# A change to a kernel

A Trainium2 kernel in raw Bass. Each change is traced through the code before it is run; then its result is given, and at the end why.

## The inputs

From the reference program:

~~~python
kernel_name = 'mk_seq_postln_d1_jaxref_r4_7acbf6'
~~~

The reference program's inputs, by name, type and shape:

~~~text
L0_attn_x: float32 [8, 1024, 256]
L0_attn_norm_w: float32 [256]
L0_attn_W_in: float32 [1024, 256]
L0_attn_conv_w: float32 [512, 1, 4]
L0_attn_conv_b: float32 [512]
L0_attn_W_dt: float32 [512, 512]
L0_attn_b_dt: float32 [512]
L0_attn_W_B: float32 [16, 512]
L0_attn_W_C: float32 [16, 512]
L0_attn_A_log: float32 [512, 16]
L0_attn_D_param: float32 [512]
L0_attn_W_out: float32 [256, 512]
L0_attn_residual_scale: float32 []
L0_ffn_w_router: float32 [256, 8]
L0_ffn_w1: float32 [8, 256, 1024]
L0_ffn_b1: float32 [8, 1024]
L0_ffn_w2: float32 [8, 1024, 256]
L0_ffn_b2: float32 [8, 256]
~~~

## The kernel

This version passes the check below. Parts that the changes do not touch are left out, as marked.

~~~python
import numpy as np
import concourse.bass as bass
from concourse import mybir
from contextlib import ExitStack
F32 = mybir.dt.float32
I32 = mybir.dt.int32
U32 = mybir.dt.uint32
ALU = mybir.AluOpType
ACT = mybir.ActivationFunctionType
AX = mybir.AxisListType
B, L, DM, DI, NS = 8, 1024, 256, 512, 16
E, HF, CAP = 8, 1024, 768
T = 20
NB = 52
LP = NB * T
NC = 2 * NB
NQ = 2 * NC
CH = 704
def ok(j):
    return 0 <= j < NB
class Router:
    def __init__(self, RB, IO):
        self.lg = RB[:, 0:512].rearrange("p (j e) -> p j e", e=8)
        self.p = RB[:, 512:1024].rearrange("p (j e) -> p j e", e=8)
        self.vl = RB[:, 1024:2048].rearrange("p (n j e) -> p n j e", n=2, e=8)
        self.oh = RB[:, 2048:3072].rearrange("p (n j e) -> p n j e", n=2, e=8)
        self.mm = RB[:, 3072:3584].rearrange("p (e j) -> p e j", e=8)
        self.r = RB[:, 3584:3776].rearrange("p (n j) -> p n j", n=3)
        self.pk = RB[:, 3776:3904].rearrange("p (n j) -> p n j", n=2)
        self.ek = RB[:, 3904:4032].rearrange("p (n j) -> p n j", n=2)
        self.io = IO
class Part:
    def __init__(self, rt, lo, hi):
        def tok(t):
            return t[:, 8 * lo:8 * hi]
        self.shape = [128, 8 * (hi - lo), 8]
        self.lg, self.p = tok(rt.lg), tok(rt.p)
        self.top, self.sum = tok(rt.r[:, 0]), tok(rt.r[:, 1])
        self.vl, self.oh = [tok(rt.vl[:, n]) for n in range(2)], [tok(rt.oh[:, n]) for n in range(2)]
        self.pk, self.ek = [tok(rt.pk[:, n]) for n in range(2)], [tok(rt.ek[:, n]) for n in range(2)]
        self.mm = rt.mm.rearrange("p e (b j) -> p j b e", j=8)[:, lo:hi]
        self.io = rt.io.unsqueeze(1).to_broadcast(self.shape)
    def each(self, t):
        return t.unsqueeze(2).to_broadcast(self.shape)
def logits_less_top(eng, t, done, k):
    eng.tensor_reduce(t.top, t.lg, AX.X, ALU.max).then_inc(done, 1)
    eng.wait_ge(done, k + 1)
    eng.tensor_tensor(t.p, t.lg, t.each(t.top), ALU.subtract).then_inc(done, 1)
def probabilities(eng, t, done, k):
    eng.tensor_reduce(t.sum, t.p, AX.X, ALU.add).then_inc(done, 1)
    eng.wait_ge(done, k + 1)
    eng.reciprocal(t.sum, t.sum).then_inc(done, 1)
    eng.wait_ge(done, k + 2)
    eng.tensor_tensor(t.p, t.p, t.each(t.sum), ALU.mult).then_inc(done, 1)
# ... lines 55 to 68 left out
def both_choices(eng, t, done, k):
    eng.wait_ge(done, k)
    oh0, oh1 = [t.oh[n].rearrange("p (j b) e -> p j b e", b=8) for n in range(2)]
    eng.tensor_tensor(t.mm, oh0, oh1, ALU.add).then_inc(done, 1)
EARLY = 7
def ssm_phase(nc, d, YA, X2d, LGd, Bd, Cd, RB, IOE):
    ctx = ExitStack()
    with ctx:
        def sb(name, shape, dt=F32):
            return ctx.enter_context(nc.sbuf_tensor(name, shape, dt))
        def sem(name):
            return ctx.enter_context(nc.semaphore(name))
        DA = sb("DA", [128, 4, 8, 4, 16, 11])
        H = sb("H", [128, 3, 4, CH])
        BB = sb("BB", [128, 2, 16, 4, 10])
        CB = sb("CB", [128, 2, 16, 4, 10])
        WIN = RB[:, 0:2048].rearrange("p (k n) -> p k n", k=2)
        WDT = RB[:, 2048:4096].rearrange("p (k n) -> p k n", k=4)
        WBC = sb("WBC", [128, 4, 64])
        WO = sb("WO", [128, 4, 256])
        WR = sb("WR", [128, 2, 8])
        ID = sb("ID", [128, 128])
        MEAN = sb("MEAN", [128, 128])
        CD = sb("CD", [128, 4, 4, 128])
        SM = sb("SM", [128, 96])
        AS = SM[:, 0:64].rearrange("p (a n) -> p a n", a=4)
        CW = SM[:, 64:80].rearrange("p (a k) -> p a k", a=4)
        PV = SM[:, 80:92].rearrange("p (k a) -> p k a", k=3)
        NW = SM[:, 92:94]
        SC = SM[:, 94:96]
        CST = sb("CST", [128, 4])
        XT = sb("XT", [128, 2, 2, 160])
        XN = sb("XN", [128, 2, 2, 160])
        RST = sb("RST", [128, 160])
        XB = sb("XB", [128, 4, 8, 23])
        TA = sb("TA", [128, 4, 8, 20])
        TB = sb("TB", [128, 4, 8, 20])
        XC = sb("XC", [128, 2, 4, 8, 20])
        DX = sb("DX", [128, 2, 4, 8, 21])
        DT = sb("DT", [128, 2, 4, 8, 20])
        SG = sb("SG", [128, 2, 4, 8, 21])
        Z = sb("Z", [128, 4, 8, 20])
        BS = sb("BS", [16, 2, 8, 10])
        CS = sb("CS", [64, 4, 8, 10])
        XR = sb("XR", [80, 2, 256])
        VV = sb("VV", [80, 2, 256])
        BN = sb("BN", [80, 2, 6])
        MVR = sb("MVR", [80, 2, 2])
        NM = sb("NME", [80, 2])
        SD = sb("SD", [80, 2])
        X2T = sb("X2T", [128, 4, 80])
        LGS = sb("LGS", [80, 2, 2, 8])
        SQ = sb("SQ", [128, 4, 64])
        SN = sb("SN", [128, 2, 4])
        HALF = sb("HALF", [128, 4])
        FC = sb("FC", [128, 2, 4])
        CAR = sb("CAR", [128, 4, 64])
        PM = ctx.enter_context(nc.psum_tensor("PM", [128, 2048], F32))
        PAZ = ctx.enter_context(nc.psum_tensor("PAZ", [128, 1024], F32))
        PA, PZ = PAZ[:, 0:512], PAZ[:, 512:1024]
        BOTH = PAZ[:].rearrange("p (m n) -> p m n", m=2)[:, :, 0:320]
        YB = [ctx.enter_context(nc.psum_tensor(f"YB{i}", [128, 512], F32)) for i in range(2)]
        s_small, s_wload, s_pre, s_prea = sem("small"), sem("wload"), sem("pre"), sem("prea")
        s_xt = [sem("xt0"), sem("xt1")]
        s_bd = [sem("bd0"), sem("bd1")]
        s_cd = [sem("cd0"), sem("cd1")]
        s_bb = [sem(f"bb{n}") for n in range(2)]
        s_cb = [sem(f"cb{n}") for n in range(2)]
        s_xr, s_x2d, s_ya = sem("xr"), sem("x2d"), sem("ya")
        s_lgd = [sem("lgd0"), sem("lgd1")]
        s_sq, s_ms, s_root, s_rs, s_xb, s_th, s_ex = (
            sem("sq"), sem("ms"), sem("root"), sem("rs"), sem("xb"), sem("th"), sem("ex"))
        s_bcs, s_ln, s_dth, s_tg, s_z64, s_da, s_x2t, s_hsq = (
            sem("bcs"), sem("sp"), sem("dth"), sem("tg"), sem("z64"), sem("da"), sem("x2t"), sem("hsq"))
        s_halo, s_sgh, s_dx, s_dxh, s_hc, s_slot = sem("halo"), sem("sgh"), sem("dx"), sem("dxh"), sem("hc"), sem("slot")
        s_min, s_dt, s_xn, s_pow, s_fac, s_car = (
            sem("min"), sem("dt"), sem("xn"), sem("pow"), sem("fac"), sem("car"))
        s_ve, s_sd, s_x2 = sem("ve"), sem("sd"), sem("x2")
        s_br, s_ssum, s_cv, s_gt, s_dtp = sem("br"), sem("ssum"), sem("cv"), sem("gt"), sem("dtp")
        s_nrm, s_ys, s_op, s_tr, s_lg = sem("nrm"), sem("ys"), sem("op"), sem("tr"), sem("lg")
        s_xc, s_u, s_sg, s_m1, s_ca, s_scan, s_red = (
            sem("xc"), sem("u"), sem("sg"), sem("m1"), sem("ca"), sem("scan"), sem("red"))
        s_z, s_v, s_bn, s_mv, s_lgs = sem("z"), sem("v"), sem("bn"), sem("mv"), sem("lgs")
        s_el, s_er, s_ee = sem("el"), sem("er"), sem("ee")
        early = Part(Router(RB, IOE), 0, EARLY)
        KD = 0.5 / (0.0495 + 1e-8)
        PRE_C, PRE_CV, PRE_W, N_PRE = 9, 27, 29, 35
        loads = [
            (WIN, d["w_in"].rearrange("(a p) n -> p a n", p=128)),
            (WDT, d["w_dt"].rearrange("(a p) n -> p a n", p=128)),
            (WBC[:], d["w_bc"].rearrange("(a p) n -> p a n", p=128)),
            (WO[:], d["w_out"].rearrange("(a p) n -> p a n", p=128)),
            (WR[:], d["w_router"].rearrange("(a p) n -> p a n", p=128)),
        ]
        W_ALL = 16 * len(loads)
        def cols(c):
            return 11 if c < NC - 1 else 1 + (L - 1) % 10
        def rows(c):
            return min(10, cols(c))
        def decays(c, g):
            return DA[:, c % 4, 4 * g:4 * g + 4].rearrange("p b a n t -> p b (a n t)")[:, :, 0:64 * cols(c)]
        def U(c):
            return PM[:, 320 * (c % 2):320 * (c % 2) + 320].rearrange("p (a b t) -> p a b t", a=4, b=8)
        def DBX(u):
            return PM[:, 640 + CH * (u % 2):640 + CH * (u % 2) + CH]
        def YP(q):
            return YB[q % 2][:, 0:160]
        def NP(q):
            return YB[1 - q % 2][:, 256:320]
        def two(j):
            return 32 * (j // 2 + 1)
        def one(j):
            return 16 * (j // 2 + 1)
        users_pa = [
            (3, s_ms, lambda j: j + 1),
            (2, s_xb, lambda j: j + 1),
            (2, s_xc, lambda j: j + 1),
            (2, s_ex, lambda j: 4 * j + 2),
            (-2, s_x2t, lambda j: j + 1),
            (1, s_sg, lambda j: j + 1),
            (-2, s_lgs, lambda j: j + 1),
        ]
        MS, BR0, CV0, DT1, TR, GT1, LG = range(7)
        users_pz = [
            (2, s_xb, lambda j: j + 1),
            (2, s_xc, lambda j: j + 1),
            (2, s_bcs, lambda j: 4 * j + 4),
            (-1, s_v, lambda j: j + 1),
            (1, s_sg, lambda j: j + 1),
        ]
        BR1, CV1, DT0, OP, GT0 = range(5)
        def wait_free(eng, users, i, k):
            for n in range(1, 3 * len(users)):
                w, m = i + (k - n) // len(users), (k - n) % len(users)
                ahead, done, value = users[m]
                if ok(w + ahead):
                    eng.wait_ge(done, value(w + ahead))
                    return
        def parts(j):
            lo, hi = max(T * j - 10, 0), min(T * j + 10, L)
            cut = min(hi, (lo // 128 + 1) * 128)
            return [(l, h, l - (T * j - 10)) for l, h in ((lo, cut), (cut, hi)) if h > l]
        def lg_written(eng, j):
            for k in (j - 1, j):
                if ok(k):
                    eng.wait_ge(s_lgd[k % 2], 16 * 4 * sum(len(parts(m)) for m in range(k % 2, k + 1, 2)))
        def lg_out(eng, j):
            eng.wait_ge(s_lgs, j + 1)
            for b in range(4):
                for l, h, r in parts(j):
                    eng.dma_start(LGd[l % 128:l % 128 + h - l, 8 * (l // 128) + b:8 * (l // 128) + b + 5:4, :],
                                  LGS[20 * b + r:20 * b + r + h - l, j % 2]).then_inc(s_lgd[j % 2], 16)
        def sync_program(eng):
            eng.dma_start(SM[:], d["small"]).then_inc(s_small, 16)
            eng.dma_start(XT[:, 0], d["xT"][0]).then_inc(s_xt[0], 16)
            eng.dma_start(ID[:], d["ident"]).then_inc(s_small, 16)
            eng.dma_start(IOE, d["consts"][:, 448:456]).then_inc(s_el, 16)
            for i in range(-4, NB + 3):
                for s in range(16):
                    r, u = s // 4, s % 4
                    q = 4 * i + r
                    if s == 0 and ok(i + 4) and i + 4 > 0:
                        j = i + 4
                        if j >= 2:
                            eng.wait_ge(s_xn, j - 1)
                        eng.dma_start(XT[:, j % 2], d["xT"][j]).then_inc(s_xt[j % 2], 16)
                    if u == 0 and 0 <= q + 1 < NQ:
                        p = q + 1
                        c, g = p // 2, p % 2
                        eng.wait_ge(s_bd[(c // 2) % 2], two(c // 2))
                        if p >= 2:
                            eng.wait_ge(s_m1, 4 * (p - 2) + 4)
                        eng.dma_start(BB[:, p % 2].rearrange("p n b t -> p (n b t)"),
                                      Bd[c, g].rearrange("n e -> (n e)").partition_broadcast(128)
                                      ).then_inc(s_bb[p % 2], 16)
                    if u == 1 and 0 <= q + 1 < NQ:
                        p = q + 1
                        c, g = p // 2, p % 2
                        eng.wait_ge(s_cd[(c // 2) % 2], two(c // 2))
                        if p >= 2:
                            eng.wait_ge(s_hc, 4 * (p - 2) + 4)
                        eng.dma_start(CB[:, p % 2].rearrange("p n b t -> p (n b t)"),
                                      Cd[c, g].rearrange("n e -> (n e)").partition_broadcast(128)
                                      ).then_inc(s_cb[p % 2], 16)
                    if s == 1 and ok(i - 3) and i - 3 < NB - 1:
# ... lines 254 to 259 left out
                    if s == 2 and ok(i - 2):
                        j = i - 2
                        eng.wait_ge(s_x2, 2 * (j + 1))
                        for to, done in ((X2d, s_x2d), (YA, s_ya)):
                            for b in range(4):
                                eng.dma_start(to.rearrange("(g b r) n -> b r g n", g=2, b=4)[b, T * j:T * j + T],
                                              VV[20 * b:20 * b + 20]).then_inc(done, 16)
                    if s == 11 and ok(i + 2):
                        j = i + 2
# ... lines 269 to 280 left out
                    if s == 14 and ok(i):
                        if i > 0:
                            eng.wait_ge(s_v, i)
                        for b in range(4):
                            eng.dma_start(XR[20 * b:20 * b + 20],
# ... lines 286 to 292 left out
        def scalar_program(eng):
# ... lines 294 to 301 left out
            DUE = [0, 3, 3, 10, 12, 18, 19, 27, 35, 41, 43, 50, 56, 56, 58, 64, 64]
            def exp_a(j, n):
                c = 2 * j + n // 2
                v = decays(c, n % 2).rearrange("p b (a t) -> p b a t", t=cols(c))[:, :, :, 1:cols(c)]
                eng.activation(v, v, ACT.Exp, scale=16.0).then_inc(s_da, 1)
            def last_tanh(n0, n1):
                j, c = NB - 1, NC - 1
                k = cols(c)
                for n in range(n0, n1):
                    a, m = n // 16, n % 16
                    eng.activation(
                        DA[:, c % 4].rearrange("p b a n t -> p b (a n t)")[:, :, 0:64 * k].rearrange(
                            "p b (a n t) -> p b a n t", a=4, n=16)[:, :, a, m, 1:k],
                        DT[:, j % 2, a, :, 10:9 + k], ACT.Tanh, scale=AS[:, a, m:m + 1]).then_inc(s_z64, 1)
            for i in range(-4, NB + 3):
                for s in range(16):
                    q = 4 * i + s // 4
                    if s % 4 == 0 and 1 <= q <= NQ - 2:
                        eng.wait_ge(s_scan, 4 * q)
                        if q >= 2:
                            eng.wait_ge(s_nrm, q - 1)
                        eng.activation(SQ[:], H[:, (q - 1) % 3].rearrange(
                            "p u (a t) -> p u a t", t=11)[:, :, :, 10], ACT.Square).then_inc(s_hsq, 1)
                    if s == 0 and ok(i + 3):
# ... lines 326 to 446 left out
        def vector_program(eng):
            eng.memset(MEAN[:], 1.0 / 256).then_inc(s_pre, 1)
            eng.memset(HALF[:], -0.5).then_inc(s_pre, 1)
            for col, val in enumerate((1e-6, 1e-5, -0.0505 * KD, 1.0)):
# ... lines 451 to 471 left out
            eng.wait_ge(s_pre, N_PRE - 1)
            eng.tensor_scalar(WO[:], WO[:], SC[:, 0:1], None, ALU.mult).then_inc(s_pre, 1)
            def vw(t):
                return t.rearrange("p a b t -> p b a t")
            def dt_x(c):
                j, t = c // 2, slice(10 * (c % 2), 10 * (c % 2) + 10)
                eng.wait_ge(s_dt, j + 1)
                eng.wait_ge(s_xc, j + 1)
                if c >= 2:
                    eng.wait_ge(s_m1, 8 * (c - 1))
                eng.tensor_tensor(U(c), DT[:, j % 2, :, :, t], XC[:, j % 2, :, :, t], ALU.mult).then_inc(s_u, 1)
                if c == 0:
                    eng.wait_ge(s_u, 1)
                    eng.memset(U(0).rearrange("p a b t -> p (a b) t")[:, :, 0:9], 0.0).then_inc(s_u, 1)
            def mult(q, u):
                c, g = q // 2, q % 2
                if u == 0:
                    eng.wait_ge(s_bb[q % 2], one(q))
                    eng.wait_ge(s_u, c + 2)
                if 4 * q + u >= 2:
                    eng.wait_ge(s_scan, 4 * q + u - 1)
                k = cols(c)
                eng.tensor_tensor(
                    DBX(u)[:, 0:64 * k].rearrange("p (a n t) -> p a n t", a=4, n=16)[:, :, :, 1:k],
                    U(c)[:, :, 4 * g + u, 0:k - 1].unsqueeze(2).to_broadcast([128, 4, 16, k - 1]),
                    BB[:, q % 2, :, u, 0:k - 1].unsqueeze(1).to_broadcast([128, 4, 16, k - 1]), ALU.mult).then_inc(s_m1, 1)
            def carry(q, u):
                k = cols(q // 2)
                o = PM[:, 640:640 + 2 * CH].rearrange("p (u n) -> p u n", u=2)[:, :, 0:64 * k].rearrange(
                    "p u (a t) -> p u a t", t=k)[:, :, :, 0]
                if 4 * q + u >= 2:
                    eng.wait_ge(s_scan, 4 * q + u)
                if q < 2:
                    eng.memset(o, 0.0).then_inc(s_ca, 1)
                else:
                    if u == 0:
                        eng.wait_ge(s_car, q - 1)
                    eng.tensor_copy(o, CAR[:, u:u + 2]).then_inc(s_ca, 1)
            def scan(q, u):
                eng.wait_ge(s_m1, 4 * q + u + 1)
                eng.wait_ge(s_ca, 2 * q + u // 2 + 1)
                c, g = q // 2, q % 2
                if u == 0:
                    if q >= 2:
                        eng.wait_ge(s_da, q - 1)
                    if c == NC - 1:
                        eng.wait_ge(s_slot, 1)
                    if q >= 3:
                        eng.wait_ge(s_ys, 3 * (q - 2))
                n = 64 * cols(c)
                eng.tensor_tensor_scan(H[:, q % 3, u, 0:n], decays(c, g)[:, u], DBX(u)[:, 0:n], 0.0, ALU.mult,
                                       ALU.add).then_inc(s_scan, 1)
            def norm_sum(q):
                eng.wait_ge(s_nrm, q + 1)
                if q >= 2:
                    eng.wait_ge(s_pow, q - 1)
                eng.tensor_reduce(SN[:, q % 2], NP(q).rearrange("p (u a) -> p u a", u=4), AX.X,
                                  ALU.add).then_inc(s_red, 1)
            def z_out(q):
                c, g = q // 2, q % 2
                j, cc = c // 2, c % 2
                k = rows(c)
                o = vw(Z[:, :, 4 * g:4 * g + 4, 10 * cc:10 * cc + k])
                yv = YP(q).rearrange("p (u a t) -> p u a t", u=4, a=4)[:, :, :, 0:k]
                eng.wait_ge(s_ys, 3 * (q + 1))
                if q % 4 == 0 and j > 0:
                    eng.wait_ge(s_op, j)
                    eng.wait_ge(s_sgh, j)
                eng.wait_ge(s_sg, j + 1)
                eng.tensor_tensor(o, yv, vw(SG[:, j % 2, :, 4 * g:4 * g + 4, 10 * cc:10 * cc + k]),
                                  ALU.mult).then_inc(s_z, 1)
            for i in range(-4, NB + 3):
                live = ok(i)
                for s in range(16):
                    r, u = s // 4, s % 4
                    q = 4 * i + r
                    if s == 6 and ok(i + 2):
                        j = i + 2
                        eng.wait_ge(s_th, j + 1)
                        if j >= 2:
                            eng.wait_ge(s_dtp, 2 * (j - 1))
                            eng.wait_ge(s_dx, j - 1)
                        eng.scalar_tensor_tensor(
                            XC[:, j % 2].rearrange("p (m a) b t -> p m (a b t)", m=2),
                            TB[:].rearrange("p (m a) b t -> p m (a b t)", m=2), 1.0, BOTH,
                            ALU.add, ALU.mult).then_inc(s_xc, 1)
                    if live and u % 2 == 0:
                        mult(q, u)
                        carry(q, u)
                        mult(q, u + 1)
                    if u == 2 and 1 <= q <= NQ - 2:
                        norm_sum(q - 1)
                    if s == 2 and live:
                        dt_x(2 * i + 1)
                    if s == 6 and ok(i + 1):
                        dt_x(2 * i + 2)
                    if live:
                        scan(q, u)
                    if u == 0 and 0 <= q - 3 < NQ:
                        z_out(q - 3)
                    if s == 6 and i == NB:
                        eng.wait_ge(s_el, 32)
                        eng.wait_ge(s_dtp, 2 * NB)
                        logits_less_top(eng, early, s_er, 0)
                        eng.wait_ge(s_ee, 1)
                        probabilities(eng, early, s_er, 2)
                    if s == 9 and i == NB:
                        choice(eng, early, 0, s_er, 5)
                    if s == 14 and i == NB:
                        choice(eng, early, 1, s_er, 11)
                        both_choices(eng, early, s_er, 16)
                    if s == 13 and ok(i - 1):
                        j = i - 1
                        eng.wait_ge(s_op, j + 1)
                        eng.wait_ge(s_xr, 64 * (j + 1))
                        if j > 0:
                            eng.wait_ge(s_x2d, 64 * j)
                            eng.wait_ge(s_ya, 64 * j)
                            eng.wait_ge(s_tr, j)
                        eng.scalar_tensor_tensor(
                            VV[:].rearrange("p a b -> p (a b)"), XR[:].rearrange("p a b -> p (a b)"), 2.0,
                            PZ[0:80, :], ALU.mult, ALU.add).then_inc(s_v, 1)
                        eng.wait_ge(s_v, j + 1)
                        for g in range(2):
                            eng.bn_stats(BN[:, g], VV[:, g]).then_inc(s_bn, 1)
                        eng.wait_ge(s_bn, 2 * (j + 1))
                        if j > 0:
                            eng.wait_ge(s_sd, j)
                        for g in range(2):
                            eng.bn_aggr(MVR[:, g], BN[:, g]).then_inc(s_mv, 1)
                    if s == 15 and ok(i + 1):
                        j = i + 1
                        eng.wait_ge(s_tg, j + 1)
                        if j >= 2:
                            eng.wait_ge(s_z, 4 * (j - 1))
                        eng.scalar_tensor_tensor(
                            SG[:, j % 2, :, :, 1:21].rearrange("p (m a) b t -> p m (a b) t", m=2),
                            TB[:].rearrange("p (m a) b t -> p m (a b) t", m=2), 1.0,
                            BOTH.rearrange("p m (n t) -> p m n t", t=20), ALU.add, ALU.mult).then_inc(s_sg, 1)
                    if s == 15 and ok(i - 2):
                        j = i - 2
                        eng.wait_ge(s_lg, j + 1)
                        if j > 1:
                            lg_written(eng, j - 2)
                        eng.tensor_copy(LGS[:, j % 2].rearrange("p a b -> p (a b)"), PA[0:80, 320:336]).then_inc(s_lgs, 1)
        def gpsimd_program(eng):
            eng.wait_ge(s_pre, PRE_CV)
            for i in range(-4, NB + 3):
                live = ok(i)
                for s in range(16):
                    r, u = s // 4, s % 4
                    q = 4 * i + r
                    if s == 5 and ok(i + 1):
                        j = i + 1
                        if j >= 2:
                            eng.wait_ge(s_ys, 12 * (j - 2) + 10)
                        eng.wait_ge(s_xc, j + 1)
                        eng.tensor_tensor(DX[:, j % 2, :, :, 1:21], XC[:, j % 2],
                                          PV[:, 2, :].unsqueeze(2).unsqueeze(3).to_broadcast([128, 4, 8, 20]),
                                          ALU.mult).then_inc(s_dx, 1)
                        if j > 0:
                            eng.tensor_copy(DX[:, j % 2, :, :, 0:1], DX[:, 1 - j % 2, :, :, 20:21]).then_inc(s_dxh, 1)
                    if s == 8 and ok(i + 2) and ok(i + 3):
                        j = i + 2
                        eng.wait_ge(s_cv, 2 * (j + 1))
                        eng.tensor_copy(XB[:, :, :, 0:3], XB[:, :, :, 20:23]).then_inc(s_halo, 1)
                    if s == 14 and ok(i - 1):
                        j = i - 1
                        eng.wait_ge(s_mv, 2 * (j + 1))
                        eng.tensor_scalar(NM[:], MVR[:, :, 0], -1.0, 0.0, ALU.mult, ALU.add).then_inc(s_ve, 1)
                        eng.tensor_scalar(SD[:], MVR[:, :, 1], 1.0, 1e-5, ALU.mult, ALU.add).then_inc(s_ve, 1)
                        eng.wait_ge(s_ve, 2 * (j + 1))
                        eng.tensor_tensor(SD[:], SD[:], HALF[0:80, 0:2], ALU.pow).then_inc(s_sd, 1)
                        eng.wait_ge(s_sd, j + 1)
                        for g in range(2):
                            eng.tensor_scalar(VV[:, g], VV[:, g], NM[:, g:g + 1], SD[:, g:g + 1],
                                              ALU.add, ALU.mult).then_inc(s_x2, 1)
                    if s == 10 and ok(i + 2):
                        j = i + 2
                        eng.wait_ge(s_ex, 4 * (j + 1))
                        eng.tensor_scalar(TA[:], TA[:], 1e13, 0.0, ALU.min, ALU.max).then_inc(s_min, 1)
                    if s == 14 and ok(i + 2):
                        j = i + 2
                        eng.wait_ge(s_dth, j + 1)
                        if j >= 2:
                            eng.wait_ge(s_z64, 64 * (j - 1))
                            eng.wait_ge(s_u, 2 * j - 1)
                        eng.tensor_scalar(DT[:, j % 2], TA[:], 0.0495 / 0.5, 0.0505, ALU.mult, ALU.add).then_inc(s_dt, 1)
                    if s == 1 and ok(i) and i > 0:
                        j = i
                        eng.wait_ge(s_sg, j)
                        if j >= 2:
                            eng.wait_ge(s_z, 4 * (j - 1))
                        eng.tensor_copy(SG[:, j % 2, :, :, 0:1], SG[:, 1 - j % 2, :, :, 20:21]).then_inc(s_sgh, 1)
                    if u == 2 and 1 <= q <= NQ - 2:
                        p = q - 1
                        eng.wait_ge(s_red, p + 1)
                        eng.tensor_tensor(FC[:, p % 2], SN[:, p % 2], HALF[:], ALU.pow).then_inc(s_pow, 1)
                        eng.wait_ge(s_pow, p + 1)
                        eng.tensor_scalar(FC[:, p % 2], FC[:, p % 2], 1.25, 1.0, ALU.mult, ALU.min).then_inc(s_fac, 1)
                        eng.wait_ge(s_fac, p + 1)
                        eng.wait_ge(s_ca, 2 * (p + 2))
                        eng.tensor_tensor(CAR[:], H[:, p % 3].rearrange("p u (a t) -> p u a t", t=11)[:, :, :, 10],
                                          FC[:, p % 2].unsqueeze(2).to_broadcast([128, 4, 64]),
                                          ALU.mult).then_inc(s_car, 1)
                    if s == 14 and ok(i + 3):
                        j = i + 3
                        eng.wait_ge(s_rs, j + 1)
                        if j >= 2:
                            eng.wait_ge(s_gt, 2 * (j - 1))
                        eng.tensor_tensor(XN[:, j % 2], XT[:, j % 2], RST[:].unsqueeze(1).to_broadcast([128, 2, 160]),
                                          ALU.mult).then_inc(s_xn, 1)
                    if i == NB - 2 and s == 0:
                        k = cols(NC - 1)
                        eng.memset(DA[:, (NC - 1) % 4].rearrange("p b a n t -> p b (a n t)")[:, :, 0:64 * k].rearrange(
                            "p b (a t) -> p b a t", t=k)[:, :, :, 0], 0.0).then_inc(s_slot, 1)
                    if live:
                        k, n = cols(q // 2), rows(q // 2)
                        h = H[:, q % 3, u, 0:64 * k].rearrange("p (a n t) -> p a n t", a=4, n=16)[:, :, :, 0:n]
                        cb = CB[:, q % 2, :, u, 0:n].unsqueeze(1).to_broadcast([128, 4, 16, n])
                        if u == 0:
                            eng.wait_ge(s_cb[q % 2], one(q))
                        eng.wait_ge(s_scan, 4 * q + u + 1)
                        eng.tensor_tensor(h, h, cb, ALU.mult).then_inc(s_hc, 1)
        def tensor_program(eng):
            def y_sum(q, n0, n1):
                if not 0 <= q < NQ:
                    return
                k, w = cols(q // 2), rows(q // 2)
                hv = H[:, q % 3, :, 0:64 * k].rearrange("p u (a n t) -> p u a n t", a=4, n=16)
                yv = YP(q).rearrange("p (u a t) -> p u a t", u=4, a=4)[:, :, :, 0:w]
                if n0 == 0:
                    c, g = q // 2, q % 2
                    j, cc = c // 2, c % 2
                    eng.wait_ge(s_dx, j + 1)
                    if j > 0:
                        eng.wait_ge(s_dxh, j)
                    if q >= 2:
                        eng.wait_ge(s_z, q - 1)
                    if 1 <= q < NQ:
                        eng.wait_ge(s_red, min(q, NQ - 2))
                    eng.matmul(yv, ID[:], DX[:, j % 2, :, 4 * g:4 * g + 4, 10 * cc:10 * cc + w].rearrange(
                        "p a b t -> p b a t"), start=True, stop=False)
                    eng.wait_ge(s_hc, 4 * (q + 1))
                for n in range(n0, n1):
                    mm = eng.matmul(yv, ID[:], hv[:, :, :, n, 0:w], start=False, stop=n == 15)
                mm.then_inc(s_ys, 1)
            def project(j, c0, p):
                for a in range(2):
                    for k in range(2):
                        mm = eng.matmul(p[:, 160 * a:160 * a + 160], WIN[:, k, c0 + 128 * a:c0 + 128 * a + 128],
                                        XN[:, j % 2, k], start=k == 0, stop=k == 1)
                return mm
            def conv(j, m, p):
                eng.matmul(p[:, 0:320].rearrange("p (a n) -> p a n", a=2), ID[:],
                           PV[:, 0, 2 * m:2 * m + 2].unsqueeze(2).to_broadcast([128, 2, 160]), start=True, stop=False)
                for a in range(2):
                    for k in range(4):
                        mm = eng.matmul(p[:, 160 * a:160 * a + 160].rearrange("p (b t) -> p b t", b=8),
                                        CD[:, k, 2 * m + a], XB[:, 2 * m + a, :, k:k + 20],
                                        start=False, stop=a == 1 and k == 3)
                return mm
            def dt_proj(j, m, p):
                for a in range(2):
                    c = 256 * m + 128 * a
                    for k in range(4):
                        mm = eng.matmul(p[:, 160 * a:160 * a + 160], WDT[:, k, c:c + 128],
                                        XC[:, j % 2, k].rearrange("p b t -> p (b t)"), start=k == 0, stop=k == 3)
                return mm
            eng.wait_ge(s_pre, PRE_C)
            for i in range(-4, NB + 3):
                if i == 0:
                    eng.wait_ge(s_pre, N_PRE)
                for s in range(16):
                    r, u = s // 4, s % 4
                    q = 4 * i + r
                    if u == 0:
                        y_sum(q - 2, 11, 16)
                    if u == 0 and 1 <= q <= NQ - 2:
                        p = q - 1
                        eng.wait_ge(s_hsq, q)
                        for a in range(4):
                            mm = eng.matmul(NP(p), MEAN[:], SQ[:, :, 16 * a:16 * a + 16], start=a == 0, stop=a == 3)
                        mm.then_inc(s_nrm, 1)
                    if u == 2:
                        y_sum(q - 1, 0, 6)
                    if u == 3:
                        y_sum(q - 1, 6, 11)
                    if s == 0 and ok(i + 3):
                        j = i + 3
                        eng.wait_ge(s_sq, j + 1)
                        wait_free(eng, users_pa, i, MS)
                        for a in range(2):
                            mm = eng.matmul(PA[:, 320:480], MEAN[:], TB[:, a].rearrange("p b t -> p (b t)"),
                                            start=a == 0, stop=a == 1)
                        mm.then_inc(s_ssum, 1)
                    if s == 0 and ok(i + 2):
                        j = i + 2
                        eng.wait_ge(s_xn, j + 1)
                        if j == 0:
                            eng.wait_ge(s_pre, PRE_W)
                        if not ok(i + 3):
                            wait_free(eng, users_pa, i, BR0)
                        project(j, 0, PA).then_inc(s_br, 1)
                        wait_free(eng, users_pz, i, BR1)
                        project(j, 256, PZ).then_inc(s_br, 1)
                    if s == 2 and ok(i + 2):
                        j = i + 2
                        eng.wait_ge(s_xb, j + 1)
                        conv(j, 1, PZ).then_inc(s_cv, 1)
                    if s == 3 and ok(i + 2):
                        j = i + 2
                        wait_free(eng, users_pa, i, CV0)
                        conv(j, 0, PA).then_inc(s_cv, 1)
                    if s == 6 and ok(i + 2):
                        j = i + 2
                        eng.wait_ge(s_xc, j + 1)
                        dt_proj(j, 1, PA).then_inc(s_dtp, 1)
                    if s == 7 and ok(i + 2):
                        j = i + 2
                        dt_proj(j, 0, PZ)
                        for k in range(4):
                            mm = eng.matmul(PZ[0:64, 320:480], WBC[:, k, :],
                                            XC[:, j % 2, k].rearrange("p b t -> p (b t)"), start=k == 0, stop=k == 3)
                        mm.then_inc(s_dtp, 1)
                    if s == 9 and ok(i - 2):
                        j = i - 2
                        eng.wait_ge(s_x2, 2 * (j + 1))
                        wait_free(eng, users_pa, i, TR)
                        for g in range(2):
                            for a in range(2):
                                mm = eng.transpose(PA[:, 80 * (2 * g + a):80 * (2 * g + a) + 80],
                                                   VV[:, g, 128 * a:128 * a + 128], ID[0:80, 0:80])
                        mm.then_inc(s_tr, 1)
                    if s == 10 and ok(i - 1):
                        j = i - 1
                        eng.wait_ge(s_z, 4 * (j + 1))
                        wait_free(eng, users_pz, i, OP)
                        zf = Z[:].rearrange("p a b t -> p a (b t)")
                        for g in range(2):
                            for a in range(4):
                                mm = eng.matmul(PZ[0:80, 256 * g:256 * g + 256], zf[:, a, 80 * g:80 * g + 80],
                                                WO[:, a, :], start=a == 0, stop=a == 3)
                        mm.then_inc(s_op, 1)
                    if s == 12 and ok(i - 2):
                        j = i - 2
                        eng.wait_ge(s_x2t, j + 1)
                        wait_free(eng, users_pa, i, GT1)
                        for g in range(2):
                            for a in range(2):
                                mm = eng.matmul(PA[0:80, 320 + 8 * g:328 + 8 * g], X2T[:, 2 * g + a, :], WR[:, a, :],
                                                start=a == 0, stop=a == 1)
                        mm.then_inc(s_lg, 1)
                    if s == 12 and ok(i + 1):
                        j = i + 1
                        if not ok(i - 2):
                            wait_free(eng, users_pa, i, GT1)
                        project(j, 512, PA).then_inc(s_gt, 1)
                    if s == 13 and ok(i + 1):
# ... lines 831 to 835 left out
            def _(eng):
                sync_program(eng)
            @block.scalar
            def _(eng):
                scalar_program(eng)
            @block.vector
            def _(eng):
                vector_program(eng)
            @block.gpsimd
            def _(eng):
                gpsimd_program(eng)
            @block.tensor
            def _(eng):
                tensor_program(eng)
def moe_phase(nc, d, YA, X2d, LGd, out, RB):
    ctx = ExitStack()
    with ctx:
        def sb(name, shape, dt=F32):
            return ctx.enter_context(nc.sbuf_tensor(name, shape, dt))
        def sem(name):
            return ctx.enter_context(nc.semaphore("m_" + name))
# ... lines 857 to 860 left out
        XR = sb("XRE", [128, 2, 6, 256])
        XT = sb("XTE", [128, 2, 2, 768])
        HT = sb("HT", [128, 8, 768])
        YS = sb("YS", [128, 3, 2, 256])
        LO = sb("LO", [128, 2, 2, 8, 128])
        HI = sb("HI", [128, 2, 64, 96])
        GT = sb("GT", [128, 2, 48])
        MC = sb("MC", [128, 456])
        ID, TRI, IOL, TK, IO = MC[:, 0:128], MC[:, 128:256], MC[:, 256:384], MC[:, 384:448], MC[:, 448:456]
        ONE = sb("ONE2", [128, 128])
        MK = sb("MK", [128, 8, 64])
        CI = sb("CI", [128, 8, 64])
        POS = sb("POS", [128, 64, 8])
        rt = Router(RB, IO)
        VL, OH, MM, R, PK, EK = rt.vl, rt.oh, rt.mm, rt.r, rt.pk, rt.ek
        late = Part(rt, EARLY, 8)
        BK, DR, SL, LW, GA = [sb(n, [128, 2, 64]) for n in ("BK", "DR", "SL", "LW", "GA")]
        IX = sb("IX", [128, 3, 2, 64], I32)
        IG = sb("IG", [128, 2, 48], I32)
        BN = sb("BN2", [128, 4, 8, 6])
        MV = sb("MV2", [128, 4, 8, 2])
        SD = sb("SD2", [128, 8, 8])
        NM = sb("NM", [128, 8, 8])
        HALF = sb("HALF2", [128, 8])
        PB = [ctx.enter_context(nc.psum_tensor(f"PE{i}", [128, 512], F32)) for i in range(8)]
# ... lines 886 to 894 left out
        s_xf = [sem(f"xf{n}") for n in range(B)]
        s_bn, s_mv, s_va, s_nm, s_x3a, s_x3p, s_x3v, s_out = (
            sem("bn"), sem("mv"), sem("va"), sem("nm"), sem("x3a"), sem("x3p"), sem("x3v"), sem("out"))
        RT_P, RT_MM, RT_G, RT_IX = 6, 21, 37, 42
        XRW = X2d
        XF = HI[:].rearrange("p a b c -> p (a b c)").rearrange("p (k j n) -> p k j n", k=6, j=8)
        YF = HT[:].rearrange("p a b -> p (a b)").rearrange("p (k j n) -> p k j n", k=3, j=8)
        YB = YA.rearrange("(b r) n -> b r n", b=B)
        GP = PB[1][:, 0:96]
        IOP = PB[7][:, 0:128]
        def rows(b):
            return XF[:, b] if b < 6 else YF[:, b - 6]
        def bank(n):
            return PB[(2 + n) % 8]
        def evacuated(n):
            if n < 3:
                return s_xtc, n + 1
            e, k = (n - 3) // 22, (n - 3) % 22
            if k < 16:
                return (s_hr, s_hv)[k % 2], 8 * e + k // 2 + 1
            if k < 19:
                return s_xtc, 3 * (e + 1) + k - 15
            return s_ys, 3 * e + k - 18
        def hidden(e, m, h):
            return 3 + 22 * e + 2 * m + h
        def turned(e, c):
            return c if e == 0 else 22 * e - 3 + c
        def result(e, c):
            return 22 * (e + 1) + c
        def shares(b):
            return (6, 7) if b < B - 1 else (4, 6)
        def sync_program(eng):
# ... lines 927 to 930 left out
            for b in range(B):
                eng.dma_start(rows(b), YB[b, 10:10 + L, :].rearrange("(p j) n -> p j n", p=128)).then_inc(s_xf[b], 16)
            for b in range(B):
                o = out[L * b:L * b + L, :].rearrange("(p j) n -> p j n", p=128)
# ... lines 935 to 948 left out
            def load_w(e):
                if e >= E:
                    return
                if e >= 2:
                    eng.wait_ge(s_h, 16 * (e - 1))
                eng.dma_start(W1[:, e % 2], d["w1"][e].rearrange("(a p) n -> p a n", p=128)).then_inc(s_wl[e % 2], 16)
                if e >= 2:
                    eng.wait_ge(s_y, 3 * (e - 1))
                eng.dma_start(W2[:, e % 2], d["w2"][e].rearrange("(a p) n -> p a n", p=128)).then_inc(s_wl[e % 2], 16)
# ... lines 958 to 986 left out
        def vector_program(eng):
# ... lines 988 to 1057 left out
            def turn(e):
                if e >= E:
                    return
                if e >= 2:
                    eng.wait_ge(s_h, 16 * (e - 1))
                for c in range(3):
                    eng.wait_ge(s_xt, 3 * e + c + 1)
                    eng.tensor_copy(XT[:, e % 2, :, 256 * c:256 * c + 256],
                                    bank(turned(e, c))[:].rearrange("p (a n) -> p a n", a=2)).then_inc(s_xtc, 1)
# ... lines 1067 to 1082 left out
            def normed(b):
                eng.wait_ge(s_nm, b + 1)
                for j in range(shares(b)[1], 8):
                    eng.tensor_scalar(rows(b)[:, j], rows(b)[:, j], SD[:, b, j:j + 1], NM[:, b, j:j + 1],
                                      ALU.mult, ALU.add).then_inc(s_x3v, 1)
            for b in range(B):
# ... lines 1089 to 1092 left out
                for j in range(8):
                    eng.bn_stats(BN[:, b % 4, j], x[:, j]).then_inc(s_bn, 1)
                eng.wait_ge(s_bn, 8 * (b + 1))
                for j in range(8):
                    eng.bn_aggr(MV[:, b % 4, j], BN[:, b % 4, j]).then_inc(s_mv, 1)
                if b > 0:
                    normed(b - 1)
            normed(B - 1)
        def gpsimd_program(eng):
# ... lines 1102 to 1112 left out
            def load_e(e):
                if e >= E:
                    return
                if e >= 2:
                    eng.wait_ge(s_xt, 3 * (e - 1))
                for c in range(6):
                    eng.indirect_dma_start(
                        out=XR[:, e % 2, c], out_offset=None, in_=XRW,
                        in_offset=bass.IndirectOffsetOnAxis(ap=IG[:, 0, 6 * e + c:6 * e + c + 1].bitcast(U32), axis=0),
                        bounds_check=B * LP - 1, oob_is_err=False).then_inc(s_xe[e % 2][c // 2], 16)
# ... lines 1123 to 1139 left out
            for b in range(B):
                x = rows(b)
                eng.wait_ge(s_mv, 8 * (b + 1))
                eng.tensor_scalar(SD[:, b], MV[:, b % 4, :, 1], 1.0, 1e-5, ALU.mult, ALU.add).then_inc(s_va, 1)
                eng.tensor_scalar(NM[:, b], MV[:, b % 4, :, 0], -1.0, 0.0, ALU.mult, ALU.add).then_inc(s_va, 1)
# ... lines 1145 to 1152 left out
        def tensor_program(eng):
            eng.wait_ge(s_rt, RT_MM)
            eng.wait_ge(s_ld, 16)
            mm = MM.rearrange("p e j -> p (e j)")
            eng.matmul(PB[0][:], TRI, mm, start=True, stop=True).then_inc(s_rp, 1)
            eng.matmul(PB[1][:], ONE[:], mm, start=True, stop=True).then_inc(s_rp, 1)
            eng.wait_ge(s_rt, RT_G)
            for c in range(8):
# ... lines 1161 to 1210 left out
            def _(eng):
                sync_program(eng)
            @block.scalar
            def _(eng):
                scalar_program(eng)
            @block.vector
            def _(eng):
                vector_program(eng)
            @block.gpsimd
            def _(eng):
                gpsimd_program(eng)
            @block.tensor
            def _(eng):
                tensor_program(eng)
def build(nc, d, out):
    YA = nc.dram_tensor("YA", [B * LP, DM], F32, kind="Internal").ap()
    X2d = nc.dram_tensor("X2d", [B * LP, DM], F32, kind="Internal").ap()
    LGd = nc.dram_tensor("LGd", [128, 8 * B, E], F32, kind="Internal").ap()
    Bd = nc.dram_tensor("Bd", [NC, 2, NS, 40], F32, kind="Internal").ap()
    Cd = nc.dram_tensor("Cd", [NC, 2, NS, 40], F32, kind="Internal").ap()
    with ExitStack() as ctx:
        RB = ctx.enter_context(nc.sbuf_tensor("RB", [128, 4096], F32))
        IOE = ctx.enter_context(nc.sbuf_tensor("IOE", [128, 8], F32))
        ssm_phase(nc, d, YA, X2d, LGd, Bd, Cd, RB[:], IOE[:])
        moe_phase(nc, d, YA, X2d, LGd, out, RB[:])
def kernel(**inputs):
# ... lines 1237 to 1267 left out
    for n, v in arrays.items():
        v = np.ascontiguousarray(v)
        feed[f"in_{n}"] = v
        d[n] = nc.dram_tensor(f"in_{n}", v.shape, mybir.dt.from_np(v.dtype), kind="ExternalInput").ap()
    out = nc.dram_tensor("out_y", [B * L, DM], F32, kind="ExternalOutput").ap()
# ... lines 1273 to 1276 left out
~~~

## The check

Each version is built for the chip and then run in the instruction-level simulator with its race detector on. The run must end, and the outputs must be finite and agree with the reference within bounds. A version can fail by a data race, a semaphore race, a deadlock, NaN or inf, wrong values, a read of memory that it has not written, or a refusal by the build. The simulator fills memory that was never written with NaN and refuses most reads of bytes that still belong to an earlier tile.

## Change 1, to the kernel above

~~~diff
--- before.py
+++ after.py
@@ -174,7 +174,7 @@
         def YP(q):
             return YB[q % 2][:, 0:160]
         def NP(q):
-            return YB[1 - q % 2][:, 256:320]
+            return YB[1 - q % 2][:, 256:384]
         def two(j):
             return 32 * (j // 2 + 1)
         def one(j):
@@ -545,6 +545,8 @@
                 for s in range(16):
                     r, u = s // 4, s % 4
                     q = 4 * i + r
+                    if live and u % 2 == 0:
+                        mult(q, u)
                     if s == 6 and ok(i + 2):
                         j = i + 2
                         eng.wait_ge(s_th, j + 1)
@@ -555,8 +557,6 @@
                             XC[:, j % 2].rearrange("p (m a) b t -> p m (a b t)", m=2),
                             TB[:].rearrange("p (m a) b t -> p m (a b t)", m=2), 1.0, BOTH,
                             ALU.add, ALU.mult).then_inc(s_xc, 1)
-                    if live and u % 2 == 0:
-                        mult(q, u)
                         carry(q, u)
                         mult(q, u + 1)
                     if u == 2 and 1 <= q <= NQ - 2:
@@ -750,8 +750,8 @@
                     if u == 0 and 1 <= q <= NQ - 2:
                         p = q - 1
                         eng.wait_ge(s_hsq, q)
-                        for a in range(4):
-                            mm = eng.matmul(NP(p), MEAN[:], SQ[:, :, 16 * a:16 * a + 16], start=a == 0, stop=a == 3)
+                        for a in range(2):
+                            mm = eng.matmul(NP(p), MEAN[:], SQ[:, :, 32 * a:32 * a + 32], start=a == 0, stop=a == 1)
                         mm.then_inc(s_nrm, 1)
                     if u == 2:
                         y_sum(q - 1, 0, 6)
~~~

### Trace

1. Hunks in order.
 - Hunk 1: `NP` grows from `256:320` to `256:384`, 128 fp32 columns of a `YB` bank.
 - Hunk 2: in `vector_program`, `if live and u % 2 == 0: mult(q, u)` moves above the `s == 6 and ok(i + 2)` block and its old header goes. This touches `carry(q, u)`, `mult(q, u + 1)`, `s_m1`, `s_ca`, U, BB and DBX.
 - Hunk 3: in `tensor_program`, the norm sum becomes two matmuls over 32-column slices of SQ instead of four over 16.

2. Hunks 1 and 3, arithmetic. SQ is [128, 4, 64]. `SQ[:, :, 32 * a:32 * a + 32]` is 4 x 32 = 128 columns, equal to the 128 columns of `NP(p)`. With a = 0 and 1, all 64 columns of each u are covered. `start=a == 0, stop=a == 1` opens and closes the group. `norm_sum` views NP as `"p (u a) -> p u a", u=4`, so a = 32, and reduces it into `SN[:, q % 2]`, [128, 4]. Each sum still holds 64 terms, and the MEAN weighting is unchanged.

3. Does the wider NP collide with YP? `YP` is `0:160` of `YB[q % 2]`; NP is `256:384`, the last byte being 1536 of a 2048-byte bank. The columns are disjoint. For p, NP lies in `YB[1 - p % 2]`, as before. NP's start matmul clears bits across that bank. It is issued after `y_sum(q - 2, 11, 16)`, where q - 2 = p - 1, which uses the same bank, so that YP group has already ended in PE order. The next YP group there is y_sum(p + 1), which first waits on `s_red`. The Trainium skill's PSUM page says the bits are cleared per bank and quadrant, and that closed group needs no further accumulation. These hunks close.

4. Hunk 2, nesting. After the edit, the lines following `ALU.add, ALU.mult).then_inc(s_xc, 1)` are `carry(q, u)` and `mult(q, u + 1)` at the indentation of the `s == 6 and ok(i + 2)` body. They therefore belong to that block. `carry` now runs once per i, for i = -2 to NB - 3 = 49, only at s = 6, and without the `live` test. Formerly it ran eight times per live i.

5. First trip, i = -2, s = 6: r = 1, u = 2, q = 4·(-2) + 1 = -7. `live` is false, so the hoisted mult is skipped. XC for j = 0 is formed. Then `carry(-7, 2)`: c = -4, k = `cols(-4)` = 11, and `4 * q + u` = -26, so no wait. `q < 2` gives a memset of DBX column 0 and `s_ca` = 1.

6. Next, `mult(-7, 3)`: c = -4, g = 1. The `u == 0` branch, holding `wait_ge(s_bb...)` and `wait_ge(s_u, c + 2)`, is skipped, and -25 is below 2, so there is no scan wait. Python's modulus keeps every index legal: `U(-4)` is PM[:, 0:320], slot `4 * g + u` = 7, and `BB[:, 1]`. The build has no printed ground to refuse.

7. Have those operands been written?
 - U is written by `dt_x`. Its first call is at `s == 6 and ok(i + 1)` with i = -1, giving dt_x(0).
 - BB[:, 1] is written by the sync DMA for p = 1, issued when q = 0, at i = 0. p = 0 goes to BB[:, 0] at q = -1.
 Neither U nor BB[:, 1] has a printed writer by i = -2. The preamble of the vector program is partly left out, but BB's printed producer is the broadcast DMA. The read meets NaN fill and carries it into DBX(1).

8. Second trip, i = -1, s = 6: q = -3, q % 2 = 1, c = -2, so U(0) and BB[:, 1] again. This comes before `dt_x(0)` in code order, so the operands are still unwritten. The counts become `s_ca` = 2 and `s_m1` = 2. This trip's read of `BB[:, 1]` also has no ordering against the later DMA into BB[:, 1]: for p = 1 the `s_m1` wait is skipped because `p >= 2` is false.

9. What follows if the run goes on? At i = 0, s = 0, mult(0, 0) makes `s_m1` 3 and scan(0, 0) needs `s_m1` 1 and `s_ca` 1. scan(0, 1) passes. At s = 2, mult(0, 2) makes 4, and scan(0, 2) needs 3 and `s_ca` 2, which holds. scan(0, 3) needs 4 and 2, which holds. At s = 4, mult(1, 0) makes 5; scan(1, 0) needs `s_ca` = 2·1 + 0 + 1 = 3 and only 2 exist. The next carry lies at s = 6, behind that wait in the same queue. Vector stops forever.

10. Weighing. Hunks 1 and 3 hold. Hunk 2 breaks the run on every schedule: an unguarded mult reads BB and U before any printed writer at i = -2, well before the certain hang at scan(1, 0). The unordered BB access is a further fault. The forecast is a read of never-written memory first, with deadlock the next likeliest report.

Verdict before the run: it reads memory that it has not written, or goes out of bounds (chance of passing: 2 in 100).

### Result

The version read memory that it had not written, or went out of bounds.

~~~text
RuntimeError: Attempt to read data for psum tensor PM (id: 1) accessed memory that's uninitialized
~~~

## Trying a fix

Steps 4 to 7 found it: `carry(q, u)` and `mult(q, u + 1)` fell under `s == 6 and ok(i + 2)`. The message's PM is U, `U(-4)` at PM[:, 0:320], read by `mult(-7, 3)` before `dt_x(0)`. The pair needs its `live and u % 2 == 0` test back.

~~~diff
--- before.py
+++ after.py
@@ -558,4 +558,5 @@
                             TB[:].rearrange("p (m a) b t -> p m (a b t)", m=2), 1.0, BOTH,
                             ALU.add, ALU.mult).then_inc(s_xc, 1)
+                    if live and u % 2 == 0:
                         carry(q, u)
                         mult(q, u + 1)
~~~

With the test back, no `mult` or `carry` runs before i = 0, and every even u of a live i again yields two `s_m1` counts and one `s_ca`, which also removes step 9's deadlock. The hoisted `mult` keeps its own waits on `s_bb`, `s_u` and `s_scan`, none of which need the XC write it now precedes. What remains is the wider NP: a left-out line using columns 320 to 384 of `YB` is unlikely. Chance of passing: 93 in 100.

The patched version passed the check.

The run confirms the restored test: the patch cures the fault. It gives up no part of the change, since the hoisted `mult(q, u)`, the 128-column `NP` and the two norm matmuls all stay, and it adds no wait. These hunks passed together, so none of them is proven alone, and the patched version was not run on a chip.

## Why change 1 failed

The rule comes from the check: a version can fail by a read of memory that it has not written. Before the change, `if live and u % 2 == 0:` stood directly above all three calls, so no `mult` ran in the warm-up trips, before `dt_x` had filled U.

A chip would be harmed: by step 9's counts, recounted from the code, Vector hangs at `scan(1, 0)` (not run).

The trace in hindsight. The forecast was right, and by the right cause; steps 4, 5 and 7 decided it.

Step 7 is false in "meets NaN fill and carries it into DBX(1)": the message shows the read itself refused.

Step 8's claim of no ordering for the later BB DMA rests partly on left-out lines that feed `s_bd`; the result does not settle it.

Step 9's counts recount correctly, but that hang was never reached. The patched version has neither it nor the early BB read, since the guard is back.

To carry over. When a guarded call is moved up past another `if`, check which block now owns the lines left behind. Run them at the trips that the old guard kept out, such as the warm-up trips, and recount the semaphore increments that later waits need.
